# A change to a kernel

A Trainium2 kernel in Tile. Each change is traced through the code before it is run; then its result is given, and at the end why.

## The inputs

From the reference program:

~~~python
kernel_name = 'mk_adaln_ffn_d2_seqx_r8_5d5998'
~~~

The reference program's inputs, by name, type and shape:

~~~text
x: float32 [64, 32, 512]
itok_B_8_3872: int32 [64]
itok_B_2_6: int32 [64]
L0_cond_log_dt: float32 [32]
L0_cond_C: float32 [32, 64, 2]
L0_cond_log_A_real: float32 [32, 64]
L0_cond_A_imag: float32 [32, 64]
L0_cond_D: float32 [32]
L0_ffn_weight: float32 [512, 512]
L0_ffn_lora_A: float32 [8, 512, 16]
L0_ffn_lora_B: float32 [8, 16, 512]
L0_ffn_gw1: float32 [32, 512]
L0_ffn_gb1: float32 [32]
L0_ffn_ln_gamma: float32 [32]
L0_ffn_ln_beta: float32 [32]
L0_ffn_gw2: float32 [8, 32]
L0_ffn_gb2: float32 [8]
L1_cond_W_gate: float32 [1376, 512]
L1_cond_W_up: float32 [1376, 512]
L1_cond_W_down: float32 [512, 1376]
L1_cond_A_gate: float32 [1, 16, 16, 512]
L1_cond_B_gate: float32 [1, 16, 1376, 16]
L1_cond_A_up: float32 [1, 16, 16, 512]
L1_cond_B_up: float32 [1, 16, 1376, 16]
L1_cond_A_down: float32 [1, 16, 16, 1376]
L1_cond_B_down: float32 [1, 16, 512, 16]
L1_ffn_gate_w: float32 [16, 512]
L1_ffn_w_gate_up: float32 [16, 256, 512]
L1_ffn_w_down: float32 [16, 512, 128]
L1_ffn_shared_w_gate_up: float32 [1024, 512]
L1_ffn_shared_w_down: float32 [512, 512]
~~~

## The kernel

This version passes the check below. Parts that the changes do not touch are left out, as marked.

~~~python
from contextlib import ExitStack
import numpy as np
import concourse.bass as bass
import concourse.tile as tile
from concourse import mybir
from concourse._compat import with_exitstack
F32 = mybir.dt.float32
I32 = mybir.dt.int32
AF = mybir.ActivationFunctionType
ALU = mybir.AluOpType
AX = mybir.AxisListType
PSUM = bass.MemoryType.PSUM
DRAM = bass.MemoryType.DRAM
P = 128
B, H, L = 64, 32, 512
NS = 64
TB, NTB = 512, 4
HB = TB // B
NC = L // P
NT = B * H // P
E0, R0, G0 = 8, 16, 32
CAP = int(3.0 * B * H / E0)
F, NF = 1376, 11
E1 = 16
NS1 = 4
NTE = 47
NTU = 42
NA, NB = 16, 32
NQ = NA + NB
KW = 640
SLOT = 1536
GB = 8
NG, TG = B // GB, GB * H
HG = GB // 2
RK = 16
TW = HG * RK // 2
DW = L // 2 + 2 * TW
FP = NF * P
NJ = (NF + 1) // 2
NQ_A = NC + NJ
AW = 2 * RK * NQ_A
TWO_PI_HI = 6.28125
TWO_PI_LO = 2.0 * np.pi - 6.28125
LN2_HI = 0.693145751953125
LN2_LO = np.log(2.0) - 0.693145751953125
MAGIC = 12582912.0
EDGE = 3.1415925
C_ID, C_ONE, C_POS, C_L, C_R = 0, 128, 256, 304, 308
C_SGN, C_B1, C_B2, C_IOTA = 310, 311, 315, 319
C_OWN = 335
C_HALF = 339
NCONST = 355
D_UP, D_COL, D_TOK = 0, 128, 256
NDISP = 272
def _constants():
# ... lines 56 to 58 left out
    c[:, C_ONE : C_ONE + P] = 1.0
    c[:, C_POS : C_POS + NA] = NB * np.arange(NA)
    c[:, C_POS + NA : C_POS + NQ] = np.arange(NB)
    for j in range(NC):
        c[:, C_L + j] = j * P + p
    c[:, C_R] = p % RK
    c[:, C_OWN : C_OWN + HG] = 0.5 * (p[:, None] % HG == np.arange(HG))
    for which in range(2):
        for half in range(2):
            at = C_HALF + (which * 2 + half) * HG
            mine = (p // RK % 2 == which ^ half)[:, None] & (p[:, None] // (2 * RK) == np.arange(HG))
            c[:, at : at + HG] = 0.5 * mine
    c[:, C_SGN] = np.where(p < NS, 1.0, -1.0)
    for at, phase in ((C_B1, p < NS), (C_B2, p >= NS)):
        beta = np.where(phase, np.pi / 2, 0.0)
        c[:, at] = beta
        c[:, at + 1] = beta / (2 * np.pi)
        c[:, at + 2] = -EDGE - beta
        c[:, at + 3] = EDGE - beta
    c[:, C_IOTA : C_IOTA + E1] = E1 - np.arange(E1)
    d = np.zeros((P, NDISP), np.float32)
    d[:, D_UP : D_UP + P] = p[:, None] < p[None, :]
    d[:, D_COL : D_COL + P] = p
    n = np.arange(NT)
    h, b = n % NTB * HB + p[:, None] // 16, n // NTB * 16 + p[:, None] % 16
    d[:, D_TOK : D_TOK + NT] = b // HG * P + h * HG + b % HG
    return c, d
@with_exitstack
def kernel_body(ctx: ExitStack, tc: tile.TileContext, a: dict, out: bass.AP):
    nc = tc.nc
    mm, tt, ts = nc.tensor.matmul, nc.vector.tensor_tensor, nc.vector.tensor_scalar
    stt, red = nc.vector.scalar_tensor_tensor, nc.vector.tensor_reduce
    const = ctx.enter_context(tc.tile_pool(name="const", bufs=1))
    keep = ctx.enter_context(tc.tile_pool(name="keep", bufs=1, side="right"))
    dram = ctx.enter_context(tc.tile_pool(name="dram", bufs=1, space=DRAM))
    ps_mm = ctx.enter_context(tc.tile_pool(name="ps_mm", bufs=2, space=PSUM))
    ps_td = ctx.enter_context(tc.tile_pool(name="ps_td", bufs=2, space=PSUM))
    ps_acc = ctx.enter_context(tc.tile_pool(name="ps_acc", bufs=4, space=PSUM))
    def bank(pool, name):
        return pool.tile([P, TB], F32, tag="bank", name=name)
    def over(x, n):
        return x.unsqueeze(2).to_broadcast([x.shape[0], x.shape[1], n])
    def rows(x, n):
        return x.unsqueeze(1).to_broadcast([x.shape[0], n, x.shape[1]])
    cst = const.tile([P, NCONST], F32, name="cst")
    s4 = const.tile([P, 5, H], F32, name="s4")
    nc.sync.dma_start(s4, a["s4"])
    nc.sync.dma_start(cst, a["cst"])
    dsk = const.tile([1, H], F32, name="dsk")
    nc.gpsimd.dma_start(dsk, a["dskip"])
    ints = const.tile([P, 2, B], I32, name="ints")
    nc.gpsimd.dma_start(ints[:, 0, :], a["length"].partition_broadcast(P))
    nc.gpsimd.dma_start(ints[:, 1, :], a["lora_idx"].partition_broadcast(P))
    row0 = const.tile([P, 3 * G0 + E0], F32, name="row0")
    nc.gpsimd.dma_start(row0, a["row0"].partition_broadcast(P))
    gw2 = const.tile([G0, E0], F32, name="gw2")
    nc.gpsimd.dma_start(gw2, a["gw2"])
    ag = const.tile([P, NC, G0 + P], F32, name="ag")
    nc.gpsimd.dma_start(ag, a["ag"])
    gw = const.tile([P, NC, E1], F32, name="gw")
    nc.gpsimd.dma_start(gw, a["gw"])
    ident = cst[:, C_ID : C_ID + P]
    ones = cst[:, C_ONE : C_ONE + P]
    def col(i):
        return cst[:, i : i + 1]
    def top2(v, oh, best, low, pool):
        t, n = v.shape[1], v.shape[2]
        iota = rows(cst[:, C_IOTA : C_IOTA + n], t)
        at = pool.tile([P, t], F32, tag="top_at", name="top_at")
        cand = pool.tile([P, t, n], F32, tag="top_cand", name="top_cand")
        rest = pool.tile([P, t, n], F32, tag="top_rest", name="top_rest")
        for k in range(2):
            x = v if k == 0 else rest
            red(best[:, k, :], x, AX.X, ALU.max)
            tt(cand, x, over(best[:, k, :], n), ALU.is_equal)
            tt(cand, cand, iota, ALU.mult)
            red(at, cand, AX.X, ALU.max)
            tt(oh[:, k, :, :], cand, over(at, n), ALU.is_equal)
            if k == 0:
                stt(rest, oh[:, 0, :, :], low, v, ALU.mult, ALU.add)
    xall = keep.tile([P, NC, H, B], F32, name="xall")
    xT = [xall[:, :, tb * HB : (tb + 1) * HB, :] for tb in range(NTB)]
    xT = [x.rearrange("p c h b -> p c (h b)") for x in xT]
    nc.sync.dma_start(xT[0], a["xT"][0])
    first = ExitStack()
    wl0 = first.enter_context(tc.tile_pool(name="wl0", bufs=1))
    w0 = wl0.tile([P, NC + 1, L], F32, name="w0")
    nc.sync.dma_start(w0, a["w0"])
    kpad = dram.tile([H, KW], F32, name="kpad")
    intf = const.tile([P, 2, B], F32, name="intf")
    mlen = const.tile([P, NC, B], F32, name="mlen")
    by_hand = {mybir.EngineType.PE, mybir.EngineType.DVE, mybir.EngineType.Activation}
    ordered = ExitStack()
    ordered.enter_context(tc.manual_schedule(engines=by_hand))
    cond = ExitStack()
    wcond = cond.enter_context(tc.tile_pool(name="wcond", bufs=1, side="right"))
    lora = cond.enter_context(tc.tile_pool(name="lora", bufs=2, side="right"))
    wc = wcond.tile([P, NF, 2 * L], F32, name="wc")
    wn = wcond.tile([P, NF, 2, DW], F32, name="wn")
    room = [
        [lora.tile([P, 2 * FP], F32, tag="wb", name="kgen"), 2 * FP],
        [lora.tile([P, 2, NC, P], F32, tag="wr", name="kgen_more", bufs=1).rearrange("p k c t -> p (k c t)"), NC * 2 * P],
    ]
    def small(n=H):
        part = next(r for r in room if r[1] >= n)
        part[1] -= n
        return part[0][:, part[1] : part[1] + n]
    def by_head(n, k):
        return small(n * k).rearrange("p (n k) -> p n k", k=k)
    zero = small(P - 1)[:H]
    nc.gpsimd.memset(zero, 0.0)
    nc.gpsimd.dma_start(kpad[:, 0 : P - 1], zero)
    def exp_parts(x, n):
        k, r, m = small(n), small(n), small(n)
        s = small(n).bitcast(I32)
        ts(k, x, float(np.log2(np.e)), -126.0, ALU.mult, ALU.max)
        ts(k, k, 126.0, MAGIC, ALU.min, ALU.add)
        ts(k, k, MAGIC, None, ALU.subtract)
        stt(r, k, -LN2_HI, x, ALU.mult, ALU.add)
        stt(r, k, -LN2_LO, r, ALU.mult, ALU.add)
        ts(m, r, 1.0 / 5040, None, ALU.mult)
        for c in (1.0 / 720, 1.0 / 120, 1.0 / 24, 1.0 / 6, 0.5, 1.0):
            stt(m, m, c, r, ALU.add, ALU.mult)
        ts(s, k, 127.0, 8388608.0, ALU.add, ALU.mult)
        return m, s.bitcast(F32)
    def reduced(o, theta, k, at):
        if at is None:
            ts(k, theta, 1.0 / (2 * np.pi), MAGIC, ALU.mult, ALU.add)
            ts(k, k, MAGIC, None, ALU.subtract)
        else:
            ts(k, theta, 1.0 / (2 * np.pi), col(at + 1), ALU.mult, ALU.add)
            ts(k, k, MAGIC, MAGIC, ALU.add, ALU.subtract)
        stt(o, k, -TWO_PI_HI, theta, ALU.mult, ALU.add)
        stt(o, k, -TWO_PI_LO, o, ALU.mult, ALU.add)
        if at is None:
            ts(o, o, -EDGE, EDGE, ALU.max, ALU.min)
        else:
            ts(o, o, col(at + 2), col(at + 3), ALU.max, ALU.min)
    def taken(o, at):
        if at is None:
            nc.scalar.activation(o, o, AF.Sin)
        else:
            nc.scalar.activation(o, o, AF.Sin, bias=col(at))
    a_im, c_both = s4[:, 2, :], s4[:, 3:5, :]
    start = small(1)
    nc.vector.memset(start, 0.0)
    nc.scalar.activation(start, start, AF.Exp)
    m, s = exp_parts(s4[:, 0:2, :].rearrange("p c h -> p (c h)"), 2 * H)
    dta = small(2 * H)
    stt(dta, m, 1.0, s, ALU.add, ALU.mult)
    dt, a_re = dta[:, 0:H], dta[:, H : 2 * H]
    im, nre = small(), small()
    tt(im, a_im, dt, ALU.mult)
    stt(nre, a_re, -1.0, dt, ALU.mult, ALU.mult)
    pos = cst[:, C_POS : C_POS + NQ]
    dec, th, kk, sn1 = (by_head(HB, NQ) for _ in range(4))
    kk2, sn2 = by_head(HB, NA), by_head(HB, NA)
    th3, k3, sn3 = (by_head(2, H) for _ in range(3))
    ksb = by_head(HB, NB)
    p_re, q_im = small(), small()
    class Kernels:
        def __init__(self, q):
            self.q, self.hs = q, slice(q * HB, (q + 1) * HB)
        def decays(self):
            tt(dec, over(nre[:, self.hs], NQ), rows(pos, HB), ALU.mult)
            nc.scalar.activation(dec, dec, AF.Exp)
        def angles(self):
            tt(th, over(im[:, self.hs], NQ), rows(pos, HB), ALU.mult)
            reduced(sn1, th, kk, C_B1)
        def more_angles(self):
            reduced(sn2, th[:, :, 0:NA], kk2, C_B2)
        def sines(self):
            taken(sn1, C_B1)
            taken(sn2, C_B2)
        def weighed(self):
            hs = self.hs
            tt(sn1[:, :, NA:NQ], sn1[:, :, NA:NQ], dec[:, :, NA:NQ], ALU.mult)
            self.wk = kk2
            tt(self.wk, sn1[:, :, 0:NA], over(p_re[:, hs], NA), ALU.mult)
            tt(sn2, sn2, over(q_im[:, hs], NA), ALU.mult)
            tt(self.wk, self.wk, sn2, ALU.add)
            tt(self.wk, self.wk, dec[:, :, 0:NA], ALU.mult)
        def products(self):
            self.kp = bank(ps_td, f"kp_{self.q}")
            for i in range(HB):
                mm(self.kp[:NA, i * NB : (i + 1) * NB], self.wk[:, i, :], sn1[:, i, NA:NQ], start=True, stop=True)
        def to_memory(self):
            hs = self.hs
            nc.vector.tensor_copy(ksb[:NA], self.kp[:NA, 0 : HB * NB].rearrange("a (h b) -> a h b", b=NB))
            tt(ksb[0:1, :, 0], ksb[0:1, :, 0], dsk[:, hs], ALU.add)
            to = kpad[hs, P - 1 : P - 1 + L].rearrange("h (a b) -> a h b", b=NB)
            nc.scalar.dma_start(to, ksb[:NA])
        def steps(self):
            return [
                lambda: (self.decays(), self.angles()),
                lambda: (self.more_angles(), self.sines()),
                self.weighed,
                self.products,
                self.to_memory,
            ]
    early = Kernels(0)
    early.decays()
    nc.vector.tensor_copy(th3[:, 0, :], im)
    ts(th3[:, 1, :], im, 0.5, None, ALU.mult)
    reduced(sn3, th3, k3, None)
    taken(sn3, None)
    early.angles()
    early.more_angles()
    early.sines()
    m, s = exp_parts(nre, H)
    e1, t0, t1 = small(), small(), small()
    tt(e1, m, s, ALU.mult)
    stt(e1, s, -1.0, e1, ALU.add, ALU.add)
    cm1, n_re, n_im = small(), small(), small()
    stt(cm1, sn3[:, 1, :], -2.0, sn3[:, 1, :], ALU.mult, ALU.mult)
    stt(n_re, cm1, 1.0, e1, ALU.add, ALU.mult)
    tt(n_re, n_re, cm1, ALU.add)
    stt(n_im, e1, 1.0, sn3[:, 0, :], ALU.add, ALU.mult)
    def product(out, x, re, im, sign=1):
        tt(by_re, x, rows(re, 2), ALU.mult)
        tt(by_im, x, rows(im, 2), ALU.mult)
        parts = by_re[:, 0, :], by_im[:, 1, :]
        tt(out[0], *parts[::sign], ALU.subtract)
        tt(out[1], by_re[:, 1, :], by_im[:, 0, :], ALU.add)
    v, by_re, by_im = (by_head(2, H) for _ in range(3))
    product((v[:, 0, :], v[:, 1, :]), c_both, n_re, n_im)
    rden = small()
    tt(t0, a_re, a_re, ALU.mult)
    tt(t1, a_im, a_im, ALU.mult)
    tt(t0, t0, t1, ALU.add)
    nc.vector.reciprocal(rden, t0)
    ts(rden, rden, 2.0, None, ALU.mult)
    product((t0, t1), v, a_re, a_im, -1)
    stt(p_re, t0, col(C_SGN), rden, ALU.mult, ALU.mult)
    tt(q_im, t1, rden, ALU.mult)
    early.weighed()
    early.products()
    nc.vector.tensor_copy(intf, ints)
    early.to_memory()
    for j in range(NC):
        ts(mlen[:, j, :], intf[:, 0, :], col(C_L + j), None, ALU.is_gt)
    row_a, row_b = const.tile([P, B], I32, name="row_a"), const.tile([P, 2, NG], I32, name="row_b")
    own = const.tile([P, 2, NG], I32, name="own")
    rows_f = const.tile([P, B + 2 * NG], F32, name="rows_f")
    nc.gpsimd.dma_start(own, a["lora_own"])
    def table_rows():
        ts(rows_f[:, 0:B], intf[:, 1, :], float(P), col(C_L), ALU.mult, ALU.add)
        nc.vector.tensor_copy(row_a, rows_f[:, 0:B])
        nc.vector.tensor_copy(rows_f[:, B:], own.rearrange("p k g -> p (k g)"))
        ts(rows_f[:, B:], rows_f[:, B:], float(RK), col(C_R), ALU.mult, ALU.add)
        nc.vector.tensor_copy(row_b.rearrange("p k g -> p (k g)"), rows_f[:, B:])
    def adapters(g):
        wa = lora.tile([P, GB, AW], F32, tag="wa", name=f"wa_{g}", bufs=1)
        for b in range(GB):
            at = bass.IndirectOffsetOnAxis(ap=row_a[:, g * GB + b : g * GB + b + 1], axis=0)
            last = nc.gpsimd.indirect_dma_start(wa[:, b, :], None, a[f"la{b // HG}"], at)
        wb = lora.tile([P, 2 * FP], F32, tag="wb", name=f"wb_{g}")
        wd = lora.tile([P, L], F32, tag="wd", name=f"wd_{g}")
        with tc.issue_after(last.ins):
            for which in range(2):
                at = bass.IndirectOffsetOnAxis(ap=row_b[:, which, g : g + 1], axis=0)
                nc.gpsimd.indirect_dma_start(wb[:, which * FP : (which + 1) * FP], None, a[f"lb{which}"], at)
            at = bass.IndirectOffsetOnAxis(ap=row_b[:, 0, g : g + 1], axis=0)
            nc.gpsimd.indirect_dma_start(wd, None, a["ld"], at)
        return wa.rearrange("p b (i q) -> p b i q", q=NQ_A), wb, wd
    def columns(g, j):
        lo = j // NJ * RK
        src = got[g][0][:, :, lo : lo + RK, NC + j % NJ].rearrange("p (h s b) r -> p s h b r", h=2, s=2)
        for half in range(2):
            at = half * (TW + L // 2)
            to = wn[:, j, :, at : at + TW].rearrange("p s (b r) -> p s b r", r=RK)
            nc.vector.tensor_copy(to, src[:, :, half])
    def gathered_down(g):
        wr = lora.tile([P, 2, NC, P], F32, tag="wr", name=f"wr_{g}", bufs=1)
        for half in range(2):
            src = got[g][0][:, half * HG : (half + 1) * HG, :, 0:NC].rearrange("p b i c -> p c b i")
            nc.scalar.copy(wr[:, half].rearrange("p c (b i) -> p c b i", b=HG), src)
        return wr
    x1d = dram.tile([NTB, P, NC, TB], F32, name="x1d")
    yd = dram.tile([NTE * P, L], F32, name="yd")
    with tc.tile_pool(name="l0", bufs=1) as l0, tc.tile_pool(name="l0b", bufs=2) as l0b:
        hg = l0.tile([P, NT, G0], F32, name="hg")
        none = l0.tile([P, P], F32, name="none")
        nc.gpsimd.memset(none, 0.0)
        for t in range(NTU, NTE):
            rest = yd[t * P : (t + 1) * P, :].rearrange("p (c l) -> p c l", l=P)
            nc.gpsimd.dma_start(rest, rows(none, NC))
        tmp = [l0.tile([P, 4, P], F32, name=f"tmp_{tb}") for tb in range(NTB)]
        mu, var, rstd, nw = (l0.tile([P, NT], F32, name=x) for x in ("mu", "var", "rstd", "nw"))
        gates = l0.tile([P, NT, E0], F32, name="gates_sb")
        oh, best = l0.tile([P, 2, NT, E0], F32, name="oh0"), l0.tile([P, 2, NT], F32, name="best0")
        sg = l0.tile([P, 2, NT], F32, name="sg0")
        cn = bank(ps_acc, "counts")
        def convolved(tb, hl, yT):
            h = tb * HB + hl
            if h % 2 == 0:
                g = l0b.tile([P, 2, L], F32, tag="g", name=f"g_{h}", bufs=3)
# ... lines 356 to 358 left out
                if 4 <= h // 2 < 4 + NF:
                    j = h // 2 - 4
                    with tc.issue_after(load.ins):
                        nc.sync.dma_start(wc[:, j, :], a["cw"][j])
                        nc.sync.dma_start(wn[:, j, :, TW : TW + L // 2], a["cn"][j])
                if hl == HB - 2 and tb + 1 < NTB:
                    with tc.issue_after(load.ins):
                        nc.sync.dma_start(xT[tb + 1], a["xT"][tb + 1])
# ... lines 367 to 393 left out
        def normed(tb):
            ns = slice(tb * 4, tb * 4 + 4)
            h, m, v, r, w = hg[:, ns, :], mu[:, ns], var[:, ns], rstd[:, ns], nw[:, ns]
            sq = l0b.tile([P, 4, G0], F32, tag="sq", name=f"sq_{tb}", bufs=1)
            red(m, h, AX.X, ALU.add)
            ts(m, m, 1.0 / G0, None, ALU.mult)
            tt(h, h, over(m, G0), ALU.subtract)
            tt(sq, h, h, ALU.mult)
            red(v, sq, AX.X, ALU.add)
            ts(v, v, 1.0 / G0, 1e-5, ALU.mult, ALU.add)
            nc.scalar.activation(r, v, AF.Sqrt)
            nc.vector.reciprocal(r, r)
            tt(w, r, r, ALU.mult)
            tt(w, w, v, ALU.mult)
            ts(w, w, -0.5, 1.5, ALU.mult, ALU.add)
            tt(r, r, w, ALU.mult)
            tt(h, h, over(r, G0), ALU.mult)
            tt(h, h, rows(row0[:, G0 : 2 * G0], 4), ALU.mult)
            tt(h, h, rows(row0[:, 2 * G0 : 3 * G0], 4), ALU.add)
            ts(h, h, 0.0, None, ALU.max)
        def turned(tb):
            tr = bank(ps_td, f"hgT_{tb}")
            for i in range(4):
                nc.tensor.transpose(tr[:G0, i * P : (i + 1) * P], hg[:, tb * 4 + i, :], ident)
            hT = l0b.tile([P, TB], F32, tag="tw", name=f"hT_{tb}")
            nc.scalar.copy(hT[:G0], tr[:G0, :])
            return hT
        def gated(tb, hT):
            gp = bank(ps_td, f"gates_{tb}")
            for i in range(4):
                mm(gp[:, i * E0 : (i + 1) * E0], hT[:G0, i * P : (i + 1) * P], gw2, start=True, stop=True)
            return gp
        def chosen(tb, gp):
            ns = slice(tb * 4, tb * 4 + 4)
            to = gates[:, ns, :]
            tt(to, gp[:, 0 : 4 * E0].rearrange("p (n e) -> p n e", e=E0), rows(row0[:, 3 * G0 :], 4), ALU.add)
            top2(to, oh[:, :, ns, :], best[:, :, ns], -1e30, l0)
        def counted(tb):
            for n in range(tb * 4, tb * 4 + 4):
                mm(cn[:, 0 : 2 * E0], ones, oh[:, :, n, :], start=(n == 0), stop=(n == NT - 1))
        def main(yT, ps, o, cs=range(NC)):
            for c in cs:
                mm(
                    ps,
                    w0[:, c, o * P : (o + 1) * P],
                    yT[:, c, :],
                    start=(c == 0),
                    stop=(c == NC - 1),
                )
        def added(tb, o, ps):
            tt(xT[tb][:, o, :], xT[tb][:, o, :], ps, ALU.add)
        toeplitz = []
        for tb in range(NTB):
            yT = l0b.tile([P, NC, TB], F32, tag="yT", name=f"yT_{tb}")
            steps = Kernels(tb + 1).steps() if tb + 1 < NTB else []
            for hl in range(HB):
                convolved(tb, hl, yT)
                if hl < len(steps):
                    steps[hl]()
                if hl == 1 and tb > 0:
                    counted(tb - 1)
                j = (tb - 2) * HB + hl
                if 0 <= j < NF:
                    columns(0, j)
# ... lines 458 to 470 left out
            if tb == NTB - 1:
                nc.scalar.activation(l0.tile([P, 1], F32, name="one_exp"), col(C_SGN), AF.Exp)
# ... lines 473 to 475 left out
            if tb < NTB - 1:
# ... lines 477 to 481 left out
                added(tb, 3, ps[3])
        tt(sg[:, 1, :], best[:, 1, :], best[:, 0, :], ALU.subtract)
        nc.scalar.activation(sg[:, 1, :], sg[:, 1, :], AF.Exp)
        added(NTB - 1, 0, ps[0])
        counted(NTB - 1)
        ps.append(bank(ps_acc, f"main_{NTB - 1}_3"))
        main(yT, ps[3], 3)
        ts(sg[:, 0, :], sg[:, 1, :], 1.0, None, ALU.add)
        nc.vector.reciprocal(sg[:, 0, :], sg[:, 0, :])
        tt(sg[:, 1, :], sg[:, 1, :], sg[:, 0, :], ALU.mult)
        for k in range(2):
            tt(oh[:, k, :, :], oh[:, k, :, :], over(sg[:, k, :], E0), ALU.mult)
        allowed = l0.tile([P, 2, E0], F32, name="allowed")
        ts(
            allowed,
            cn[:, 0 : 2 * E0].rearrange("p (k e) -> p k e", e=E0),
            float(CAP),
            1.0 / R0,
            ALU.is_le,
            ALU.mult,
        )
        for k in range(2):
            tt(oh[:, k, :, :], oh[:, k, :, :], rows(allowed[:, k, :], NT), ALU.mult)
        wgt = l0.tile([P, NT * E0], F32, name="wgt")
        tt(wgt, oh[:, 0, :, :].rearrange("p n e -> p (n e)"), oh[:, 1, :, :].rearrange("p n e -> p (n e)"), ALU.add)
        def weighed(tb):
            flat = tmp[tb].rearrange("p i (e r) -> p (i e) r", r=R0)
            tt(flat, flat, over(wgt[:, tb * 4 * E0 : (tb + 1) * 4 * E0], R0), ALU.mult)
        def across(tb):
            tr = bank(ps_td, f"tmpT_{tb}")
            for i in range(4):
                nc.tensor.transpose(tr[:, i * P : (i + 1) * P], tmp[tb][:, i, :], ident)
            tw = l0b.tile([P, TB], F32, tag="tw", name=f"tw_{tb}")
            nc.scalar.copy(tw, tr)
            return tw
        def raised(tb, tw):
            for o in range(NC):
                up = bank(ps_acc, f"lora_{tb}_{o}")
                mm(up, w0[:, NC, o * P : (o + 1) * P], tw, start=True, stop=True)
                added(tb, o, up)
            nc.gpsimd.dma_start(x1d[tb], xT[tb])
# ... lines 523 to 534 left out
    zd = dram.tile([NT * P, L], F32, name="zd")
    wshared = ctx.enter_context(tc.tile_pool(name="wshared", bufs=1))
    sw = [wshared.tile([P, SLOT], F32, name=f"sw_{j}") for j in range(NS1)]
    for j in range(NS1):
        nc.sync.dma_start(sw[j], a["sw"][j])
    glu = ctx.enter_context(tc.tile_pool(name="glu", bufs=2))
    rt = ctx.enter_context(tc.tile_pool(name="rt", bufs=1))
    disp = rt.tile([P, NDISP], F32, name="disp")
    nc.gpsimd.dma_start(disp, a["disp"])
    lg = rt.tile([P, NT, E1], F32, name="lg")
    oh = rt.tile([P, 2, NT, E1], F32, name="oh")
    best, shr = rt.tile([P, 2, NT], F32, name="best"), rt.tile([P, 2, NT], F32, name="shr")
    mx, sm = rt.tile([P, NT], F32, name="mx"), rt.tile([P, NT], F32, name="sm")
    both = rt.tile([P, NT, E1], F32, name="both")
    posi = rt.tile([P, 2, NT], I32, name="posi")
    tok = rt.tile([P, NTE + 1], I32, name="tok")
    of_tile = rt.tile([1, NTE + 1], I32, name="of_tile")
    zT = xT
    NE = NT * E1
    def logits(q):
        lp = bank(ps_td, f"lp_{q}")
        for c in range(NC):
            mine = xall[:, c, :, q * 16 : (q + 1) * 16]
            mm(lp[:E1, :], gw[:, c, :], mine, start=(c == 0), stop=(c == NC - 1))
        lt = glu.tile([P, TB], F32, tag="si", name=f"lt_{q}")[:E1, :]
        nc.scalar.copy(lt, lp[:E1, :])
        return lt
    def by_tokens(q, lt):
        lp = bank(ps_td, f"lpt_{q}")
        for n in range(NTB):
            nc.tensor.transpose(lp[:, n * E1 : (n + 1) * E1], lt[:, n * P : (n + 1) * P], ident[:E1, :E1])
        to = lg[:, q * NTB : (q + 1) * NTB, :]
        nc.vector.tensor_copy(to, lp[:, 0 : NTB * E1].rearrange("p (n e) -> p n e", e=E1))
    def chosen(q):
        ns = slice(q * NTB, (q + 1) * NTB)
        x, o, b = lg[:, ns, :], oh[:, :, ns, :], best[:, :, ns]
        red(mx[:, ns], x, AX.X, ALU.max)
        tt(x, x, over(mx[:, ns], E1), ALU.subtract)
        nc.scalar.activation(x, x, AF.Exp)
        red(sm[:, ns], x, AX.X, ALU.add)
        nc.vector.reciprocal(sm[:, ns], sm[:, ns])
        tt(x, x, over(sm[:, ns], E1), ALU.mult)
        top2(x, o, b, -2.0, rt)
        tt(sm[:, ns], b[:, 0, :], b[:, 1, :], ALU.add)
        nc.vector.reciprocal(sm[:, ns], sm[:, ns])
        tt(shr[:, :, ns], b, rows(sm[:, ns], 2), ALU.mult)
        tt(both[:, ns, :], o[:, 0, :, :], o[:, 1, :, :], ALU.add)
    def gate_up(ps, tb, j, which, cs=range(NC), bs=slice(0, B)):
        to = ps.rearrange("p (h b) -> p h b", b=B)[:, :, bs]
        for c in cs:
            i = which * L + c * P
            mine = xall[:, c, tb * HB : (tb + 1) * HB, bs]
            mm(to, sw[j][:, i : i + P], mine, start=(c == 0), stop=(c == NC - 1))
    l1s = ExitStack()
    l1 = l1s.enter_context(tc.tile_pool(name="l1c", bufs=2))
    rdm = [l1.tile([P, GB * RK], F32, name=f"rdm_{half}", bufs=1) for half in range(2)]
    for half in range(2):
        nc.vector.memset(rdm[half], 0.0)
    def batches(g, c, half=None):
        lo, n = (g * GB, GB) if half is None else (g * GB + half * HG, HG)
        return xall[:, c, :, lo : lo + n]
    def ranks(g, wr):
# ... lines 597 to 606 left out
        r = l1.tile([P, 2, TG], F32, tag="r", name=f"rs_{g}")
# ... lines 608 to 616 left out
    def features(half):
        return slice(TW, DW - TW) if half == 0 else slice(0, L // 2)
    class Group:
        def __init__(self, g):
            self.g = g
            self.zp = [[bank(ps_acc, f"zp_{g}_{half}_{s}") for s in range(2)] for half in range(2)]
        def down(self, j, at):
            for half in range(2):
                lo = half * TW
                for s in range(2):
                    mm(
                        self.zp[half][s][:, 0 : DW - TW],
                        at[:, half, :],
                        wn[:, j, s, lo : lo + DW - TW],
                        start=(j == 0),
                        stop=(j == NF - 1),
                    )
        def own(self):
            for half in range(2):
                at = half * L // 2
                for s in range(2):
                    own = cst[:, C_OWN + 2 * s : C_OWN + 2 * s + 2]
                    tt(
                        rdm[half].rearrange("p (b k r) -> p k b r", k=2, r=RK)[:, half, 2 * s : 2 * s + 2],
                        self.zp[half][s][:, at : at + TW].rearrange("p (b r) -> p b r", r=RK),
                        over(own, RK),
                        ALU.mult,
                    )
            self.zt = [l1.tile([P, L], F32, tag="zt", name=f"zt_{self.g}_{half}", bufs=3) for half in range(2)]
            for half in range(2):
                for s in range(2):
                    copy = (nc.scalar.copy, nc.vector.tensor_copy)[s]
                    copy(self.zt[half][:, s * L // 2 : (s + 1) * L // 2], self.zp[half][s][:, features(half)])
        def turn_own(self):
            ps = bank(ps_td, f"rdt_{self.g}")
            for half in range(2):
                nc.tensor.transpose(ps[:, half * P : (half + 1) * P], rdm[half], ident)
            self.rd = l1.tile([P, 2 * P], F32, tag="rd", name=f"rd_{self.g}")
            nc.scalar.copy(self.rd, ps[:, 0 : 2 * P])
        def adapt(self):
            for half in range(2):
                zl = bank(ps_td, f"zl_{self.g}_{half}")
                mm(zl, self.rd[:, half * P : (half + 1) * P], got[self.g][2], start=True, stop=True)
                zt = self.zt[half]
                tt(zt, zt, zl, ALU.add)
                n = self.g * 2 + half
                nc.sync.dma_start(zd[n * P : (n + 1) * P, :], zt)
        def turn(self):
            for half in range(2):
                ps = bank(ps_td, f"ztp_{self.g}_{half}")
                for c in range(NC):
                    nc.tensor.transpose(ps[:, c * P : (c + 1) * P], self.zt[half][:, c * P : (c + 1) * P], ident)
                lo = self.g * GB + half * HG
                copy = (nc.vector.tensor_copy, nc.scalar.copy)[half]
                copy(xall[:, :, :, lo : lo + HG], ps.rearrange("p (c h b) -> p c h b", c=NC, b=HG))
    r = ranks(0, wr)
    past = None
    for g in range(NG):
        wa, wb, wd = got[g]
        this = Group(g)
        before = None
        for j in range(NF):
            ps = bank(ps_mm, f"gu_{g}_{j}")
            for which in range(2):
                half = ps[:, which * TG : (which + 1) * TG]
                for c in range(NC):
                    i = which * L + c * P
                    mm(half, wc[:, j, i : i + P], batches(g, c), start=(c == 0), stop=False)
                if which == 0 and j == 0 and past is not None:
                    past.turn_own()
                i = which * FP + j * P
                mm(half, wb[:, i : i + P], r[:, which, :], start=False, stop=True)
            si = glu.tile([P, TB], F32, tag="si", name=f"si_{g}_{j}")[:, 0:TG]
            nc.scalar.activation(si, ps[:, 0:TG], AF.Silu)
            at = glu.tile([P, TB], F32, tag="at", name=f"at_{g}_{j}")[:, 0:TG]
# ... lines 692 to 697 left out
            )
            if past is not None:
                if j == 0:
                    past.adapt()
# ... lines 702 to 706 left out
            if j == 2 and g + 1 < NG:
                got.append(adapters(g + 1))
            if before is not None:
                this.down(j - 1, before)
            before = at
# ... lines 712 to 730 left out
    def shared(tb, behind=None, midway=None, hooks=None, first=None):
        op = []
        hooks = hooks or {}
        def done(*step):
            if step in hooks:
                hooks[step]()
        def down(j, at):
            if j == 0:
                op.extend(bank(ps_acc, f"op_{tb}_{o}") for o in range(NC))
            for o in range(NC):
                i = 2 * L + o * P
                mm(op[o], sw[j][:, i : i + P], at, start=(j == 0), stop=(j == NS1 - 1))
            done("down", j)
        before = None
        for j in range(NS1):
            if j == 0 and first is not None:
                pair = first()
            else:
                banks = ps_mm if hooks else (ps_mm, ps_td)[j % 2]
                pair = []
                for which in range(2):
# ... lines 752 to 756 left out
            si = glu.tile([P, TB], F32, tag="si", name=f"ssi_{tb}_{j}")
            nc.scalar.activation(si, pair[0], AF.Silu)
            at = glu.tile([P, TB], F32, tag="at", name=f"sat_{tb}_{j}")
            product = tt(at, si, pair[1], ALU.mult)
            if j == 0:
                x1 = pools[tb // 2].tile([P, NC, TB], F32, tag="acc", name=f"x1_{tb}")
                nc.sync.dma_start(x1, x1d[tb])
                acc.append(x1)
            done("up", j)
            if behind is not None:
                with tc.issue_after(product.ins):
                    behind(j)
            if before is not None:
                down(j - 1, before)
            before = at
            if j == 1 and midway is not None:
                midway()
        down(NS1 - 1, before)
        for o in range(NC):
            tt(x1[:, o, :], x1[:, o, :], op[o], ALU.add)
    def begun():
# ... lines 778 to 787 left out
        wbig = wide.enter_context(tc.tile_pool(name="wbig", bufs=1, side="right"))
        wall.append(wbig.tile([P, E1, SLOT], F32, name="wall"))
# ... lines 790 to 794 left out
        pools.append(ctx.enter_context(tc.tile_pool(name="early", bufs=2)))
# ... lines 796 to 801 left out
    def summed(x, n, step):
        pad, s, k = n // 2 * step, 1, 0
        while s < n:
            d = s * step
            tt(x[:, 1 - k, pad:], x[:, k, pad:], x[:, k, pad - d : pad + n * step - d], ALU.add)
            s, k = 2 * s, 1 - k
        return x[:, k, pad:]
    class Places:
        def __init__(self):
            rw = routing.enter_context(tc.tile_pool(name="rtw", bufs=1))
            self.rb = routing.enter_context(tc.tile_pool(name="rtb", bufs=2))
            self.cum = rw.tile([P, 2, NE // 2 + NE], F32, name="cum")
            self.tot, self.place = rw.tile([P, NE], F32, name="tot"), rw.tile([P, NT, E1], F32, name="place")
            self.cut = rw.tile([P, 2, E1 // 2 + E1], F32, name="cut")
            self.ntl, self.base = rw.tile([P, E1], F32, name="ntl"), rw.tile([P, E1], F32, name="base")
            self.pos, self.til, self.off = (rw.tile([P, 2, NT], F32, name=x) for x in ("pos", "til", "off"))
            self.owner = rw.tile([1, NTE + 1], F32, name="owner")
            nc.vector.memset(self.cum[:, :, 0 : NE // 2], 0.0)
            nc.vector.memset(self.cut[:, :, 0 : E1 // 2], 0.0)
            self.made = []
        def counts(self):
# ... lines 823 to 826 left out
            cum, cut, ntl, base, place = self.cum, self.cut, self.ntl, self.base, self.place
            nc.vector.tensor_copy(self.tot, total[:, 0:NE])
            nc.vector.tensor_copy(cum[:, 0, NE // 2 :], total[:, 0:NE])
            upto = summed(cum, NT, E1)
            ts(ntl, upto[:, NE - E1 :], 1.0 / P, (P - 1.0) / P - 0.5 + 0.5 / P, ALU.mult, ALU.add)
            ts(ntl, ntl, MAGIC, MAGIC, ALU.add, ALU.subtract)
            nc.vector.tensor_copy(cut[:, 0, E1 // 2 :], ntl)
            self.ends = summed(cut, E1, 1)
            tt(base, self.ends, ntl, ALU.subtract)
            ts(base, base, float(P), None, ALU.mult)
            pf = place.rearrange("p n e -> p (n e)")
            tt(pf, upto, self.tot, ALU.subtract)
            tt(pf, pf, ahead[:, 0:NE], ALU.add)
            tt(place, place, rows(base, NT), ALU.add)
        def positions(self):
            pos, til, off, place = self.pos, self.til, self.off, self.place
            for k in range(2):
                tt(oh[:, k, :, :], oh[:, k, :, :], place, ALU.mult)
                red(pos[:, k, :], oh[:, k, :, :], AX.X, ALU.add)
            nc.vector.tensor_copy(posi, pos)
            ts(til, pos, 1.0 / P, -0.5 + 0.5 / P, ALU.mult, ALU.add)
            ts(til, til, MAGIC, MAGIC, ALU.add, ALU.subtract)
            stt(off, til, -float(P), pos, ALU.mult, ALU.add)
        def owners(self):
            past = self.cum[0:1].rearrange("p k n -> p (k n)").rearrange("p (t e) -> p t e", e=E1)
            at = disp[0:1, D_COL : D_COL + NTE + 1]
            tt(past, over(at, E1), rows(self.ends[0:1, :], NTE + 1), ALU.is_ge)
            red(self.owner, past, AX.X, ALU.add)
            ts(self.owner, self.owner, E1 - 1.0, None, ALU.min)
            nc.vector.tensor_copy(of_tile, self.owner)
            nc.vector.tensor_copy(of_tile[:, NTE : NTE + 1], self.ends[0:1, E1 - 1 : E1])
        def one_hot(self, i):
            k, ns = i % 2, slice(i // 2 * 4, i // 2 * 4 + 4)
            at_row = self.rb.tile([P, 4, P], F32, tag="at_row", name=f"at_row_{i}")
            at = disp[:, D_COL : D_COL + P]
            tt(at_row, rows(at, 4), over(self.off[:, k, ns], P), ALU.is_equal)
            in_tile = self.rb.tile([P, 4, NTE + 1], F32, tag="in_tile", name=f"in_tile_{i}")
            tt(in_tile, rows(at[:, 0 : NTE + 1], 4), over(self.til[:, k, ns], NTE + 1), ALU.is_equal)
            ids = disp[:, D_TOK + i // 2 * 4 : D_TOK + i // 2 * 4 + 4]
            tt(in_tile, in_tile, over(ids, NTE + 1), ALU.mult)
            self.made.append((at_row, in_tile))
        def listed(self, i):
# ... lines 869 to 879 left out
            if i == NQ_L - 1:
                nc.vector.tensor_copy(tok, self.held[:, 0 : NTE + 1])
    NQ_L = 2 * NT // 4
    def begin_places():
        chosen(NG // 2 - 1)
        places.append(Places())
    def listing(i):
        def both_engines():
            if i < NQ_L:
                places[0].one_hot(i)
            if i > 0:
                places[0].listed(i - 1)
        return both_engines
    def wflat():
        return wall[0].rearrange("p e s -> p (e s)")
    def gathered(t):
        zr = pool_of[0].tile([P, L], F32, tag="zr", name=f"zr_{t}", bufs=3)
        nc.gpsimd.indirect_dma_start(
            zr, None, zd[:, :], bass.IndirectOffsetOnAxis(ap=tok[:, t : t + 1], axis=0)
        )
        return zr
    def turned(t, zr):
        ps = bank(ps_td, f"zrp_{t}")
        for c in range(NC):
            nc.tensor.transpose(ps[:, c * P : (c + 1) * P], zr[:, c * P : (c + 1) * P], ident)
        x = pool_of[0].tile([P, NC, P], F32, tag="zx" if mm_of[0] is ps_mm else "zr", name=f"zx_{t}", bufs=2 if mm_of[0] is ps_mm else 3)
        nc.scalar.copy(x.rearrange("p c t -> p (c t)"), ps)
        return x
    def weights_of(t):
        return nc.tensor.snap(nc.tensor.value_load(of_tile[0:1, t : t + 1], min_val=0, max_val=E1 - 1) * SLOT)
    def gated(t, x, start):
        ps = bank(mm_of[0], f"egu_{t}")
        for c in range(NC):
            mm(ps[:, 0:256], x[:, c, :], wflat()[:, bass.ds(start + c * 256, 256)], start=(c == 0), stop=(c == NC - 1))
        si = pool_of[0].tile([P, P], F32, tag="esi", name=f"esi_{t}")
        nc.scalar.activation(si, ps[:, 0:P], AF.Silu)
        at = pool_of[0].tile([P, P], F32, tag="eat", name=f"eat_{t}")
        tt(at, si, ps[:, P : 2 * P], ALU.mult)
        return at
    def flipped(t, at):
        ps = bank(acc_of[0], f"eap_{t}")
        nc.tensor.transpose(ps[:, 0:P], at, ident)
        x = pool_of[0].tile([P, P], F32, tag="eax", name=f"eax_{t}")
        nc.vector.tensor_copy(x, ps[:, 0:P])
        return x
    def lowered(t, start, x):
        ps = bank(acc_of[0], f"ey_{t}")
        mm(ps, x, wflat()[:, bass.ds(start + 1024, L)], start=True, stop=True)
        y = pool_of[0].tile([P, L], F32, tag="ey", name=f"eys_{t}")
        nc.vector.tensor_copy(y, ps)
        nc.sync.dma_start(yd[t * P : (t + 1) * P, :], y)
    def worked(lo, hi, x=None):
        x = turned(lo, gathered(lo)) if x is None else x
        late, start, later = None, weights_of(lo), None
        for t in range(lo, hi):
            at = gated(t, x, start)
            if t + 1 < hi:
                later = weights_of(t + 1)
                x = turned(t + 1, gathered(t + 1))
            if late is not None:
                lowered(*late)
            late = (t, start, flipped(t, at))
# ... lines 942 to 944 left out
    def more():
        routing.close()
        pool_of.append(experts.enter_context(tc.tile_pool(name="ex", bufs=2)))
        ahead.append(turned(0, gathered(0)))
        used = nc.values_load(of_tile[0:1, NTE : NTE + 1], min_val=0, max_val=NTE)
        acc_of[0] = mm_of[0] = ps_td
        with tc.If(used > NTU):
            worked(NTU, NTE)
        acc_of[0], mm_of[0] = ps_acc, ps_mm
    hooks = {
        ("up", 0): begin_places,
        ("down", 0): lambda: places[0].counts(),
        ("up", 2): lambda: (places[0].positions(), places[0].owners()),
        ("up", 3): listing(0),
    }
# ... lines 960 to 966 left out
    pools.append(ctx.enter_context(tc.tile_pool(name="late_acc", bufs=2, side="right")))
    with tc.tile_pool(name="fin", bufs=NT) as fin:
        order = [q * NTB + tb for tb in range(NTB) for q in range(NTB)]
        pairs = []
        for n in order:
            g = [fin.tile([P, L], F32, tag=f"g{k}", name=f"g{k}_{n}", bufs=(NT, 4)[k]) for k in range(2)]
# ... lines 973 to 977 left out
        def weighed(lo, hi):
            for i in range(lo, hi):
                n, g = order[i], pairs[i]
                ts(g[0], g[0], shr[:, 0, n : n + 1], None, ALU.mult)
                stt(g[0], g[1], shr[:, 1, n : n + 1], g[0], ALU.mult, ALU.add)
        cuts = (0, 0, 4, 7, 10, 13, NT)
        shared(2, behind=lambda j: weighed(cuts[j], cuts[j + 1]))
        def routed():
            for tb in range(NTB):
                for o in range(NC):
                    ps = bank((ps_mm, ps_td)[o % 2], f"moe_{tb}_{o}")
                    by_head = ps.rearrange("p (h b) -> p h b", b=B)
                    for q in range(4):
                        src = pairs[tb * 4 + q][0][:, o * P : (o + 1) * P]
                        nc.tensor.transpose(by_head[:, :, q * 2 * GB : (q + 1) * 2 * GB], src, ident)
                    tt(acc[tb][:, o, :], acc[tb][:, o, :], ps, ALU.add)
                    if tb < NTB - 1:
                        nc.sync.dma_start(out[tb, :, o, :], acc[tb][:, o, :])
        shared(3, behind=lambda j: weighed(cuts[4 + j], cuts[5 + j]) if j < 2 else None, midway=routed)
        for o in range(NC):
            nc.sync.dma_start(out[3, :, o, :], acc[3][:, o, :])
def _layout(v):
    n = {k: np.asarray(x) for k, x in v.items()}
    def chunks(w, reverse=False):
        w = w.reshape(NC, P, -1)
        return (w[:, ::-1] if reverse else w).transpose(1, 0, 2)
    def reversed_cols(w):
        return w.reshape(w.shape[0], -1, P)[:, :, ::-1].reshape(w.shape)
    a = dict(zip(("cst", "disp"), _constants(), strict=True))
    x = n["x"].reshape(B, NTB, HB, NC, P)[..., ::-1]
    a["xT"] = x.transpose(1, 4, 3, 2, 0).reshape(NTB, P, NC, TB)
    parts = [np.broadcast_to(n["L0_cond_log_dt"][None, :], (NS, H)), n["L0_cond_log_A_real"].T]
    parts += [n["L0_cond_A_imag"].T, n["L0_cond_C"][..., 0].T, n["L0_cond_C"][..., 1].T]
    s4 = np.stack(parts, 1)
    a["s4"] = np.concatenate([s4, s4], 0)
    a["dskip"] = n["L0_cond_D"][None, :]
    a["length"], a["lora_idx"] = n["itok_B_8_3872"], n["itok_B_2_6"]
# ... lines 1015 to 1020 left out
    a["ag"] = chunks(np.concatenate([n["L0_ffn_gw1"].T, la], 1))
    w0 = chunks(reversed_cols(n["L0_ffn_weight"].T))
    lb = reversed_cols(n["L0_ffn_lora_B"].reshape(E0 * R0, L))
    a["w0"] = np.concatenate([w0, lb[:, None]], 1)
    def padded(w):
        return np.concatenate([w, np.zeros((NF * P - F, w.shape[1]), w.dtype)]).reshape(NF, P, -1)
# ... lines 1027 to 1032 left out
    def by_row(w, nk):
        return w.reshape(E1, RK, nk, P).transpose(0, 3, 1, 2)
# ... lines 1035 to 1044 left out
    def whole(gu, dn):
        return gu.reshape(2, P, NC, P), reversed_cols(dn.T)
# ... lines 1047 to 1060 left out
def kernel(**inputs):
    import concourse.bacc as bacc
    from concourse.bass_utils import run_bass_kernel_spmd
    nc = bacc.Bacc("TRN2", target_bir_lowering=False, num_devices=1)
    arrays, aps = {}, {}
    for name, x in _layout(inputs).items():
        arrays[f"in_{name}"] = x
        aps[name] = nc.dram_tensor(f"in_{name}", x.shape, mybir.dt.from_np(x.dtype), kind="ExternalInput").ap()
    out = nc.dram_tensor("out", (NTB, P, NC, TB), F32, kind="ExternalOutput").ap()
# ... lines 1070 to 1075 left out
~~~

## The check

Each version is built for the chip and then run in the instruction-level simulator with its race detector on. The run must end, and the outputs must be finite and agree with the reference within bounds. A version can fail by a data race, a semaphore race, a deadlock, NaN or inf, wrong values, a read of memory that it has not written, or a refusal by the build. The simulator fills memory that was never written with NaN and refuses most reads of bytes that still belong to an earlier tile. Tile gives a tile its slot at its first write; tiles of one tag take their slots in the order in which the code first writes them, while other ready work may be reordered; a deadlock over slots is found when the kernel is built.

## Change 1, to the kernel above

~~~diff
--- before.py
+++ after.py
@@ -168,44 +168,46 @@
     zero = small(P - 1)[:H]
     nc.gpsimd.memset(zero, 0.0)
     nc.gpsimd.dma_start(kpad[:, 0 : P - 1], zero)
+    def run(*streams):
+        while streams:
+            streams = [x for x in streams if next(x, run) is not run]
     def exp_parts(x, n):
         k, r, m = small(n), small(n), small(n)
         s = small(n).bitcast(I32)
-        ts(k, x, float(np.log2(np.e)), -126.0, ALU.mult, ALU.max)
-        ts(k, k, 126.0, MAGIC, ALU.min, ALU.add)
-        ts(k, k, MAGIC, None, ALU.subtract)
-        stt(r, k, -LN2_HI, x, ALU.mult, ALU.add)
-        stt(r, k, -LN2_LO, r, ALU.mult, ALU.add)
-        ts(m, r, 1.0 / 5040, None, ALU.mult)
+        yield ts(k, x, float(np.log2(np.e)), -126.0, ALU.mult, ALU.max)
+        yield ts(k, k, 126.0, MAGIC, ALU.min, ALU.add)
+        yield ts(k, k, MAGIC, None, ALU.subtract)
+        yield stt(r, k, -LN2_HI, x, ALU.mult, ALU.add)
+        yield stt(r, k, -LN2_LO, r, ALU.mult, ALU.add)
+        yield ts(m, r, 1.0 / 5040, None, ALU.mult)
         for c in (1.0 / 720, 1.0 / 120, 1.0 / 24, 1.0 / 6, 0.5, 1.0):
-            stt(m, m, c, r, ALU.add, ALU.mult)
-        ts(s, k, 127.0, 8388608.0, ALU.add, ALU.mult)
+            yield stt(m, m, c, r, ALU.add, ALU.mult)
+        yield ts(s, k, 127.0, 8388608.0, ALU.add, ALU.mult)
         return m, s.bitcast(F32)
-    def reduced(o, theta, k, at):
+    def sine(o, theta, k, at):
         if at is None:
-            ts(k, theta, 1.0 / (2 * np.pi), MAGIC, ALU.mult, ALU.add)
-            ts(k, k, MAGIC, None, ALU.subtract)
+            yield ts(k, theta, 1.0 / (2 * np.pi), MAGIC, ALU.mult, ALU.add)
+            yield ts(k, k, MAGIC, None, ALU.subtract)
         else:
-            ts(k, theta, 1.0 / (2 * np.pi), col(at + 1), ALU.mult, ALU.add)
-            ts(k, k, MAGIC, MAGIC, ALU.add, ALU.subtract)
-        stt(o, k, -TWO_PI_HI, theta, ALU.mult, ALU.add)
-        stt(o, k, -TWO_PI_LO, o, ALU.mult, ALU.add)
+            yield ts(k, theta, 1.0 / (2 * np.pi), col(at + 1), ALU.mult, ALU.add)
+            yield ts(k, k, MAGIC, MAGIC, ALU.add, ALU.subtract)
+        yield stt(o, k, -TWO_PI_HI, theta, ALU.mult, ALU.add)
+        yield stt(o, k, -TWO_PI_LO, o, ALU.mult, ALU.add)
         if at is None:
-            ts(o, o, -EDGE, EDGE, ALU.max, ALU.min)
-        else:
-            ts(o, o, col(at + 2), col(at + 3), ALU.max, ALU.min)
-    def taken(o, at):
-        if at is None:
+            yield ts(o, o, -EDGE, EDGE, ALU.max, ALU.min)
             nc.scalar.activation(o, o, AF.Sin)
         else:
+            yield ts(o, o, col(at + 2), col(at + 3), ALU.max, ALU.min)
             nc.scalar.activation(o, o, AF.Sin, bias=col(at))
     a_im, c_both = s4[:, 2, :], s4[:, 3:5, :]
     start = small(1)
     nc.vector.memset(start, 0.0)
     nc.scalar.activation(start, start, AF.Exp)
-    m, s = exp_parts(s4[:, 0:2, :].rearrange("p c h -> p (c h)"), 2 * H)
     dta = small(2 * H)
-    stt(dta, m, 1.0, s, ALU.add, ALU.mult)
+    def exponential(x):
+        m, s = yield from exp_parts(x, 2 * H)
+        yield stt(dta, m, 1.0, s, ALU.add, ALU.mult)
+    run(exponential(s4[:, 0:2, :].rearrange("p c h -> p (c h)")))
     dt, a_re = dta[:, 0:H], dta[:, H : 2 * H]
     im, nre = small(), small()
     tt(im, a_im, dt, ALU.mult)
@@ -223,13 +225,10 @@
             tt(dec, over(nre[:, self.hs], NQ), rows(pos, HB), ALU.mult)
             nc.scalar.activation(dec, dec, AF.Exp)
         def angles(self):
-            tt(th, over(im[:, self.hs], NQ), rows(pos, HB), ALU.mult)
-            reduced(sn1, th, kk, C_B1)
+            yield tt(th, over(im[:, self.hs], NQ), rows(pos, HB), ALU.mult)
+            yield from sine(sn1, th, kk, C_B1)
         def more_angles(self):
-            reduced(sn2, th[:, :, 0:NA], kk2, C_B2)
-        def sines(self):
-            taken(sn1, C_B1)
-            taken(sn2, C_B2)
+            yield from sine(sn2, th[:, :, 0:NA], kk2, C_B2)
         def weighed(self):
             hs = self.hs
             tt(sn1[:, :, NA:NQ], sn1[:, :, NA:NQ], dec[:, :, NA:NQ], ALU.mult)
@@ -250,47 +249,47 @@
             nc.scalar.dma_start(to, ksb[:NA])
         def steps(self):
             return [
-                lambda: (self.decays(), self.angles()),
-                lambda: (self.more_angles(), self.sines()),
+                lambda: (self.decays(), run(self.angles())),
+                lambda: run(self.more_angles()),
                 self.weighed,
                 self.products,
                 self.to_memory,
             ]
     early = Kernels(0)
-    early.decays()
-    nc.vector.tensor_copy(th3[:, 0, :], im)
-    ts(th3[:, 1, :], im, 0.5, None, ALU.mult)
-    reduced(sn3, th3, k3, None)
-    taken(sn3, None)
-    early.angles()
-    early.more_angles()
-    early.sines()
-    m, s = exp_parts(nre, H)
-    e1, t0, t1 = small(), small(), small()
-    tt(e1, m, s, ALU.mult)
-    stt(e1, s, -1.0, e1, ALU.add, ALU.add)
-    cm1, n_re, n_im = small(), small(), small()
-    stt(cm1, sn3[:, 1, :], -2.0, sn3[:, 1, :], ALU.mult, ALU.mult)
-    stt(n_re, cm1, 1.0, e1, ALU.add, ALU.mult)
-    tt(n_re, n_re, cm1, ALU.add)
-    stt(n_im, e1, 1.0, sn3[:, 0, :], ALU.add, ALU.mult)
+    rden, t0, t1 = small(), small(), small()
+    def angles():
+        yield nc.vector.tensor_copy(th3[:, 0, :], im)
+        yield ts(th3[:, 1, :], im, 0.5, None, ALU.mult)
+        yield from sine(sn3, th3, k3, None)
+        yield early.decays()
+        yield from early.angles()
+        yield from early.more_angles()
+        yield tt(t0, a_re, a_re, ALU.mult)
+        yield tt(t1, a_im, a_im, ALU.mult)
+        yield tt(t0, t0, t1, ALU.add)
+        yield nc.vector.reciprocal(rden, t0)
+        yield ts(rden, rden, 2.0, None, ALU.mult)
     def product(out, x, re, im, sign=1):
-        tt(by_re, x, rows(re, 2), ALU.mult)
-        tt(by_im, x, rows(im, 2), ALU.mult)
+        yield tt(by_re, x, rows(re, 2), ALU.mult)
+        yield tt(by_im, x, rows(im, 2), ALU.mult)
         parts = by_re[:, 0, :], by_im[:, 1, :]
-        tt(out[0], *parts[::sign], ALU.subtract)
-        tt(out[1], by_re[:, 1, :], by_im[:, 0, :], ALU.add)
+        yield tt(out[0], *parts[::sign], ALU.subtract)
+        yield tt(out[1], by_re[:, 1, :], by_im[:, 0, :], ALU.add)
     v, by_re, by_im = (by_head(2, H) for _ in range(3))
-    product((v[:, 0, :], v[:, 1, :]), c_both, n_re, n_im)
-    rden = small()
-    tt(t0, a_re, a_re, ALU.mult)
-    tt(t1, a_im, a_im, ALU.mult)
-    tt(t0, t0, t1, ALU.add)
-    nc.vector.reciprocal(rden, t0)
-    ts(rden, rden, 2.0, None, ALU.mult)
-    product((t0, t1), v, a_re, a_im, -1)
-    stt(p_re, t0, col(C_SGN), rden, ALU.mult, ALU.mult)
-    tt(q_im, t1, rden, ALU.mult)
+    def coefficients():
+        m, s = yield from exp_parts(nre, H)
+        e1, cm1, n_re, n_im, w0, w1 = (small() for _ in range(6))
+        yield tt(e1, m, s, ALU.mult)
+        yield stt(e1, s, -1.0, e1, ALU.add, ALU.add)
+        yield stt(cm1, sn3[:, 1, :], -2.0, sn3[:, 1, :], ALU.mult, ALU.mult)
+        yield stt(n_re, cm1, 1.0, e1, ALU.add, ALU.mult)
+        yield stt(n_im, e1, 1.0, sn3[:, 0, :], ALU.add, ALU.mult)
+        yield tt(n_re, n_re, cm1, ALU.add)
+        yield from product((v[:, 0, :], v[:, 1, :]), c_both, n_re, n_im)
+        yield from product((w0, w1), v, a_re, a_im, -1)
+        yield stt(p_re, w0, col(C_SGN), rden, ALU.mult, ALU.mult)
+        yield tt(q_im, w1, rden, ALU.mult)
+    run(angles(), coefficients())
     early.weighed()
     early.products()
     nc.vector.tensor_copy(intf, ints)
~~~

### Trace

1. Hunks in order.
 - `run(*streams)` is added, a Python round robin over generators.
 - `exp_parts` becomes a generator: same instructions, with scratch k, r, m, s from `small`.
 - `reduced` and `taken` merge into the generator `sine`. It touches o and k, and the Sin activation follows the clamp.
 - `dta` is now taken before the first `exp_parts` scratch. `exponential` wraps both parts.
 - `Kernels.angles` and `more_angles` become generators and `sines` is gone. `steps` calls them through `run`.
 - The early setup is split into `angles()` and `coefficients()`, issued interleaved. rden, t0, t1 are taken earlier, and w0, w1 are new scratch.
 - `product` becomes a generator over by_re, by_im.
 No PSUM bank, pool tag or DRAM access is altered.

2. Does `run` execute every body to its end? `next(x, run) is not run` drops a stream only when it is exhausted. A yielded None (from `early.decays()`) is not `run`, so it stays. The activation after the last `yield` in `sine` is issued on the resume that ends the generator. For `run(self.more_angles())`: five yields, then a sixth `next` issues Sin on sn2 and ends. Every generator call goes through `run(...)` or `yield from`: `exp_parts` in `exponential` and in `coefficients`, `sine` in three places, `product` twice, `angles` and `more_angles` in `early` and in `steps`, and `exponential`, the outer `angles` and `coefficients` in `run(...)`. None is called bare in the printed code. `m, s = yield from exp_parts(...)` receives the returned pair.

3. Scratch space. `small` uses `next(r for r in room if r[1] >= n)`, which raises if nothing fits. room[0] holds 2*FP = 2816 columns, room[1] NC*2*P = 1024.
 - Taken in the new order: zero 127, start 1, dta 64, k/r/m/s at n = 64: 256. Sum 448.
 - im, nre 64: 512. dec, th, kk, sn1 at 8*48 = 384 each: 2048. kk2, sn2 at 128 each: 2304. th3, k3, sn3 at 64 each: 2496. ksb 256: 2752. p_re, q_im 64: 2816.
 room[0] is filled exactly, as before, since only the order of dta and the scratch changed. Everything after goes to room[1]: rden, t0, t1 96; v, by_re, by_im 192; k/r/m/s at n = 32: 128; the six of `coefficients` 192. Sum 608, against 544 formerly, below 1024. Each call gets distinct columns, so no aliasing arises.

4. First `run`: a single stream, `exponential`. There are 3 + 2 + 1 + 6 + 1 = 13 yields of `exp_parts`, then `dta`. `dt`, `a_re` and then `tt(im, a_im, dt, ...)` follow after `run` returns, so dta is written by then.

5. Interleaved `run(angles(), coefficients())`: stream A goes first in each round.
 - A1, A2: th3 halves. A3 to A7: k3, k3, sn3, sn3, clamp. A8: Sin on sn3, then dec multiply and Exp. A9: th. A10 to A14: kk, kk, sn1, sn1, clamp. A15: Sin on sn1, then the first ts on kk2. A16 to A19: kk2, sn2, sn2, clamp. A20: Sin on sn2, then t0. A21 t1, A22 t0 sum, A23 reciprocal into rden, A24 rden times 2.
 - B1 to B13: exp_parts(nre). B14 e1, B15 e1. B16 cm1. B17 n_re, B18 n_im, B19 n_re. B20 to B23 first product, B24 to B27 second. B28 p_re, B29 q_im.

6. Is sn3 read by `coefficients` before its Sin is issued? The first read is B16, `stt(cm1, sn3[:, 1, :], ...)`. The Sin is in A8, eight rounds earlier. In program order the write precedes the read, so the tracker sees a RAW from ScalarE to VectorE and places the wait. B18 reads sn3[:, 0, :] likewise.

7. Is rden read early? B28 reads `rden`; its last write is A24, four rounds before. B29 also comes later. This is the shortest cross-stream margin, and it holds.

8. Do the streams overwrite each other? A writes th3, k3, sn3, dec, th, kk, sn1, kk2, sn2, t0, t1, rden. B writes its own k, r, m, s, e1, cm1, n_re, n_im, w0, w1, v, by_re, by_im, p_re, q_im. The former use of t0, t1 as product outputs is gone: the second product now writes `(w0, w1)`, and B28, B29 read those. The inputs im, nre, a_re, a_im are only read.

9. Is the arithmetic unchanged? n_im moves before the n_re addition: it reads e1 and sn3 only, while the addition reads cm1 and n_re. The second product reads v after B22 and B23 wrote both halves, and overwrites by_re at B24 after B23 read it. The sign slice `parts[::sign]` is retained. p_re and q_im take the same operands as before under new names.

10. Name capture: `w0` in `coefficients` is assigned there, so it is local, and the weight tile `w0` used in `main` and `raised` is untouched. The outer function `angles` does not shadow `early.angles()`. The local `product = tt(...)` in `shared` is separate. v, by_re, by_im, early and product are all bound before the streams start.

11. Later kernels, tb = 0, 1, 2. Step 0 now issues Sin on sn1 right after its clamp; step 1 writes kk2 and sn2 from th and takes Sin on sn2. `more_angles` never touches sn1 or kk. Weighed in step 2 still follows both Sins in trace order. For q = 1, sn1 and kk2 are rewritten after `early.products()` read them on TensorE: a WAR that the tracker records, as instruction order between those is unchanged.

12. Could an ordering cycle arise under `manual_schedule`? ACT order is now Exp start, Sin sn3, Exp dec, Sin sn1, Sin sn2. Each waits only on DVE instructions earlier in the trace, and DVE waits only on earlier ACT ones (B16 on A8). All dependencies point backward in one trace, so no cycle forms. The Exp/Sin sequence may cost table loads, which the Trainium skill's ScalarE LUT page says the compiler back end places before each activation needing one; that affects time only.

13. The tags: kgen and kgen_more are still first written in early setup, ahead of wb_0 and wr_0. The first write to kgen_more is now `exp_parts(nre)`'s k at B1; its last use is B29, before the conv loop. Its successor wr_0 comes from `gathered_down`, whose call is in lines left out, but the lifetime of kgen_more does not extend past the setup. Operands remain fp32 SBUF at partition 0, with the int32 output of s as before.

14. Weighing: no fault was found. The riskiest new access is the read of rden at B28, closed by `yield ts(rden, rden, 2.0, None, ALU.mult)` at A24, with `w0, w1` separating the product from t0, t1. The exact fit of room[0] is next, closed by the sum 2816. Forecast: the version should build, run to its end and give the same values.

Verdict before the run: it passes the check (chance of passing: 95 in 100).

### Result

The version passed the check.

## Why change 1 passed

A near version read memory that it had not written, or went out of bounds:

~~~text
RuntimeError: Attempt to read data for sbuf tensor kgen_more_110 (id: 21) accessed memory that's uninitialized
~~~

From that version to this one:

~~~diff
--- before.py
+++ after.py
@@ -170,7 +170,6 @@
     nc.gpsimd.dma_start(kpad[:, 0 : P - 1], zero)
     def run(*streams):
-        streams = list(streams)
         while streams:
-            streams = [x for x in streams if next(x, None) is not None]
+            streams = [x for x in streams if next(x, run) is not run]
     def exp_parts(x, n):
         k, r, m = small(n), small(n), small(n)
~~~

The weakest point is the stop test in `run`. `early.decays()` ends without a `return`, so `yield early.decays()` hands `run` a None while `angles()` still has work. `next(x, run) is not run` uses `run` itself as the end marker, so only exhaustion drops a stream.

The near version tested `next(x, None) is not None`. It dropped `angles()` in its eighth round, after the Sin on sn3 and the Exp on dec. Nothing after that was issued: th, sn1, sn2, t0, t1 and rden were never written.

`coefficients()` ran on. Its first read of an unwritten value is rden in `stt(p_re, w0, col(C_SGN), rden, ...)`. rden is carved after room[0] is used up (2816 of 2816 columns), so it lies in kgen_more. The message names only the tile `kgen_more_110`; rden as the column is likely, and sn1 and sn2 lie in kgen. The message also fits `ts`, `tt` and `stt` returning non-None, since otherwise an unwritten column of kgen would have been read first: dta for `ts` or `stt`, sn1 for `tt`.

In this version rden is finished in round 24 and read in round 28. The rule about None comes from the code; the refusal of the unwritten read comes from the message.

On a chip. No chip run of this version is shown, and a pass in the simulator leaves that open.

The trace in hindsight. The forecast was right. Step 2 decided it: "A yielded None (from `early.decays()`) is not `run`, so it stays". Step 7 named the read that the near version likely broke, rden at B28 after A24.

Recounted and correct: 2816 columns in room[0], 608 against 544 in room[1], 13 yields of `exp_parts`, 24 and 29 rounds.

Step 12 is false in "Each waits only on DVE instructions earlier in the trace": the Sins on sn1 and sn2 take `bias=col(at)`, which reads `cst`, loaded by `nc.sync.dma_start(cst, a["cst"])`. Its next clause, "DVE waits only on earlier ACT ones", is false too: the first `exp_parts` reads `s4` and `sine` reads `col(at + 1)` on VectorE, so DVE also waits on the loads of `s4` and `cst`. Those loads are also earlier, so the absence of a cycle stands. Step 13 leaned on left-out lines for the call of `gathered_down`. The pass settles the ordering doubts for the simulator only.

To carry over. When straight-line emission is turned into interleaved generators, check what every `yield` hands to the driver, a helper that returns None included, against the driver's end test, and check that each value crossing streams is issued before its reader.
